# A change to a kernel

A Trainium2 kernel in raw Bass. Each change is traced through the code before it is run; then its result is given, and at the end why.

## The inputs

The reference program's inputs, by name, type and shape:

~~~text
L0_attn_x: float32 [16, 256, 128]
L0_attn_W_q: float32 [128, 1024]
L0_attn_W_k: float32 [128, 1024]
L0_attn_W_v: float32 [128, 1024]
L0_attn_W_o: float32 [1024, 128]
L0_ffn_router_w: float32 [128, 8]
L0_ffn_router_b: float32 [8]
L0_ffn_W1: float32 [8, 128, 64]
L0_ffn_b1: float32 [8, 64]
L0_ffn_W2: float32 [8, 64, 128]
L0_ffn_b2: float32 [8, 128]
L1_attn_W_qkv: float32 [128, 384]
L1_attn_b_qkv: float32 [384]
L1_attn_W_out: float32 [128, 128]
L1_attn_b_out: float32 [128]
L1_attn_rel_emb_k: float32 [129, 8]
L1_attn_rel_emb_v: float32 [129, 8]
L1_ffn_router_w: float32 [128, 8]
L1_ffn_w0_kernel: float32 [8, 128, 688]
L1_ffn_w1_kernel: float32 [8, 128, 688]
L1_ffn_wo_kernel: float32 [8, 688, 128]
~~~

## The kernel

This version passes the check below. Parts that the changes do not touch are left out, as marked.

~~~python
import concourse.bass as bass
from concourse import mybir
from contextlib import ExitStack
F32 = mybir.dt.float32
BF16 = mybir.dt.bfloat16
U32 = mybir.dt.uint32
I32 = mybir.dt.int32
ALU = mybir.AluOpType
ACT = mybir.ActivationFunctionType
AX = mybir.AxisListType
P = 128
B, T, D = 16, 256, 128
NT = B * T // P
# ... lines 14 to 23 left out
class Pool:
# ... lines 25 to 31 left out
    def sb(self, name, shape, dt=F32):
        return self.ctx.enter_context(self.nc.sbuf_tensor(name, shape, dt))
    def ps(self, name, shape=(P, 512), dt=F32):
# ... lines 35 to 56 left out
HC = -(-HID // P)
# ... lines 58 to 64 left out
def front_stage(nc, a, x_all, xnT_all, ident, mask, iota_e, ltri, ones_bf, group_base, one, router, attn_load, attn_loaded, load_tables):
# ... lines 66 to 68 left out
    with Pool(nc) as m:
# ... lines 70 to 115 left out
        with nc.Block() as block:
            @block.sync
            def _(sp):
                x_dram = a["L0_attn_x"].rearrange("b (t p) d -> p (b t) d", p=P)
                for q in range(XL):
                    sp.dma_start(x_all[:, q * TPL:(q + 1) * TPL, :], x_dram[:, q * TPL:(q + 1) * TPL, :]).then_inc(x_in[q], 16)
# ... lines 122 to 136 left out
            def _(pool):
                nc.gpsimd.memset(ident[:, :], 0.0).then_inc(cs, 1)
# ... lines 139 to 150 left out
                nc.gpsimd.tensor_copy(ident_bf[:, :], ident[:, :]).then_inc(cs, 1)
# ... lines 152 to 154 left out
                nc.gpsimd.memset(one[:, :], 1.0).then_inc(cs, 1)
# ... lines 156 to 166 left out
            def _(v):
# ... lines 168 to 173 left out
                for q in range(XL):
                    v.wait_ge(x_in[q], 16)
                    for t in range(q * TPL, (q + 1) * TPL):
                        nc.vector.bn_stats(stats[:, t:t + 1, :], x_all[:, t:t + 1, :]).then_inc(norm_step, 1)
# ... lines 178 to 253 left out
            def _(act):
                act.wait_ge(var_ready, 1)
                nc.scalar.activation(rstd[:, :], rstd[:, :], ACT.Sqrt).then_inc(std_ready, 1)
                for g in range(NG):
                    act.wait_ge(xT_done, g + 1)
                    nc.scalar.activation(xnT_all[:, g * GT:(g + 1) * GT], ps_w[g % 2][:, :], ACT.Copy).then_inc(xT_ready, 1)
# ... lines 260 to 281 left out
            def _(pe):
# ... lines 283 to 295 left out
                def hidden(g, cs):
                    for c in cs:
                        if g > 0:
                            pe.wait_ge(h_ready, (g - 1) * FC0 + c + 1)
                        nc.tensor.matmul(ps_h[c][:, :], w1[:, c, :], xnT_all[:, g * GT:(g + 1) * GT], start=True, stop=True).then_inc(h_done, 1)
# ... lines 301 to 313 left out
                def outputs(g):
# ... lines 315 to 317 left out
                    for j in range(TPG):
                        rows = slice(j * P, (j + 1) * P)
# ... lines 320 to 347 left out
def attn0_stage(nc, a, x_all, xnT_all, xn_all, w_in, w_out, loaded, mask, one, zeros, ident, router, iota_e, ltri, ones_bf,
# ... lines 349 to 353 left out
    slots, skew, rv_dram = a["slots"], a["skew"], a["rv_table"]
    with Pool(nc) as m:
# ... lines 356 to 380 left out
        flat = m.sb("g1flat", [P, 2, NT])
# ... lines 382 to 427 left out
        with nc.Block() as block:
            @block.sync
            def _(sp):
# ... lines 431 to 436 left out
                for c in range(PARTS):
                    for k in range(PARTS):
                        sp.dma_start(rel_st[c * PARTS * HD + k:(c + 1) * PARTS * HD:PARTS, :, :], rparts[k][:, :, :]).then_inc(moved, 16)
# ... lines 440 to 443 left out
                for n, (it, jt, ig) in enumerate(TABLES):
# ... lines 445 to 447 left out
                    sp.dma_start(tabs[:, n, :], src).then_inc(moved, 16)
                sp.wait_ge(xnT_kept, 2)
                sp.dma_start(xnT_all[:, B * T:(B + 2) * T], xnT_all[:, 0:2 * T]).then_inc(to, 16)
# ... lines 451 to 453 left out
            def _(pool):
                def copy_x(b):
                    if b > 1:
                        pool.wait_ge(v_done, (b - 1) * COUPLES)
                    nc.gpsimd.tensor_copy(xb[b % 2][:, :], xnT_all[:, b * T:(b + 1) * T]).then_inc(xb_ready, 1)
# ... lines 459 to 465 left out
                for n in range(2):
                    row = TAB - 1 if n == 0 else 0
# ... lines 468 to 479 left out
                nc.gpsimd.tensor_tensor(pick[:, :], wide[:, 0:GH1], wide[:, GH1:GI], ALU.add).then_inc(pool_made, 1)
# ... lines 481 to 490 left out
            def _(pe):
# ... lines 492 to 528 left out
                def outputs(c):
                    pe.wait_ge(o_ready, c + 1)
                    pe.wait_ge(v_ready, c + 1)
                    rows = [slice(h * DK, (h + 1) * DK) for h in range(2)]
# ... lines 533 to 558 left out
                def positions(g, k):
                    if k == 0:
                        pe.wait_ge(y_added, B if isinstance(g, int) and g == NG - 1 else 2 * g + 3)
# ... lines 562 to 615 left out
            def _(act):
# ... lines 617 to 629 left out
                def keep_xT(b, bb):
                    act.wait_ge(xT_done, b + 1)
                    nc.scalar.activation(xT[bb][:, :], ps_t, ACT.Copy)
                    nc.scalar.activation(xnT_all[:, bass.ds(b * T, T)], ps_t, ACT.Copy).then_inc(xnT_kept, 1)
# ... lines 634 to 660 left out
            def _(v):
# ... lines 662 to 673 left out
                def moments(b):
# ... lines 675 to 677 left out
                    for j in range(2):
                        nc.vector.bn_stats(stats[:, j:j + 1, :], x_all[:, bass.ds(b * 2 + j, 1), :]).then_inc(norm_step, 1)
# ... lines 680 to 708 left out
                def first_choice(g, part):
                    d = d_all[:, bass.ds(g * TPG, TPG), :]
                    if part == 0:
                        v.wait_ge(lg_kept, g * 2 + 2)
                        step(g, 1, nc.vector.reduce_max(mx[:, :], lg[:, :, :], AX.X))
# ... lines 714 to 717 left out
                    else:
                        step(g, 6, nc.vector.tensor_reduce(idx[0][:, :], cand[0][:, :, :], AX.X, ALU.min))
# ... lines 720 to 722 left out
                def second_choice(g):
                    most = m2_all[:, bass.ds(g * TPG, TPG)]
                    step(g, 9, nc.vector.reduce_max(most, rest[:, :, :], AX.X))
# ... lines 726 to 728 left out
                    step(g, 12, nc.vector.tensor_reduce(idx[1][:, :], cand[1][:, :, :], AX.X, ALU.min))
# ... lines 730 to 736 left out
                def sums(g, k):
# ... lines 738 to 740 left out
                    nc.vector.reduce_sum(flat[:, k, bass.ds(g * TPG, TPG)], kept[k][:, :, :], AX.X).then_inc(id_step[k], 1)
                    v.wait_ge(id_step[k], s + 2)
                    nc.vector.reduce_sum(pos[k][:, :], pk[k][:, :, :], AX.X).then_inc(id_step[k], 1)
                def make_ids(g, k):
                    s = g * 7
                    t = bass.ds(g * TPG, TPG)
# ... lines 747 to 749 left out
                    nc.vector.tensor_scalar(gone[k][:, :], flat[:, k, t], -DROPPED, DROPPED, ALU.mult, ALU.add).then_inc(id_step[k], 1)
# ... lines 751 to 753 left out
                    nc.vector.tensor_tensor(real[k][:, :], slot[k][:, :], flat[:, k, t], ALU.mult).then_inc(id_step[k], 1)
                    nc.vector.tensor_tensor(send_ids[:, k, t], slot[k][:, :], gone[k][:, :], ALU.add).then_inc(ids_ready[k], 1)
                    v.wait_ge(id_step[k], s + 7)
                    nc.vector.tensor_copy(slot_ids[:, k, t], real[k][:, :])
# ... lines 758 to 760 left out
                def tables(part):
                    rk, bq, bv, edge_v, e = tin.rk, tin.bq, tin.bv, tin.edge_v, NREL - 1
                    if part == 0:
                        v.wait_ge(tin.loaded, 16 * tin.LOADS)
                        nc.vector.tensor_scalar(bias_q[:, :], bq[:, 0:1], float(HD) ** -0.5, None, ALU.mult)
                        nc.vector.tensor_copy(bias_k[:, :], bq[:, 1:2])
                        tstep(1, nc.vector.tensor_scalar(rpad[:, 0, REL - 1:BAND], rk[:, :], rk[:, e:e + 1], None, ALU.subtract))
                        tstep(2, nc.vector.tensor_scalar(rpad[:, 1, 0:NREL], rk[:, :], rk[:, 0:1], None, ALU.subtract))
                    if part == 1:
                        tstep(3, nc.vector.tensor_copy(rpad[:, 0, 0:REL - 1], rpad[:, 0, REL - 1:REL].to_broadcast([HD, REL - 1])))
                        tstep(4, nc.vector.tensor_copy(rpad[:, 1, NREL:BAND], rpad[:, 1, NREL - 1:NREL].to_broadcast([HD, REL - 1])))
# ... lines 772 to 778 left out
                    if part == 4:
                        for n in range(2):
                            nc.vector.tensor_tensor(bias_v[:, n, :, :], bv[:, :].rearrange("p (h d) -> p h d", h=H1),
                                                    bc(edge_v[:, n, :], 1, H1), ALU.add)
                        tstep(9, nc.vector.memset(fold[:, :, :], 0.0))
                    if part == 5:
                        for q in range(QUAD):
                            ins = nc.vector.tensor_reduce(fold[:, q, q * HD:(q + 1) * HD],
                                                          ident[:, :].rearrange("p (r d) -> p d r", d=HD), AX.X, ALU.add)
# ... lines 788 to 844 left out
                nc.vector.reduce_sum(esum[:, :], d_all[:, :, :], AX.X).then_inc(gate_end, 1)
# ... lines 846 to 848 left out
                nc.vector.tensor_tensor(gates[:, 0, :], esum[:, :], flat[:, 0, :], ALU.mult).then_inc(gate_end, 1)
                nc.vector.tensor_tensor(m2_all[:, :], m2_all[:, :], esum[:, :], ALU.mult).then_inc(gate_end, 1)
                v.wait_ge(gate_end, 4)
                nc.vector.tensor_tensor(gates[:, 1, :], m2_all[:, :], flat[:, 1, :], ALU.mult)
# ... lines 853 to 857 left out
def clear_dram(sp, zeros, slots_dram, skew, zeroed):
# ... lines 859 to 862 left out
    for p in range(0, HP, ZP):
        sp.dma_start(skew[0][:, p:p + ZP, 2 * BAND:2 * PITCH], some).then_inc(zeroed, 16)
        sp.dma_start(skew[1][:, p:p + ZP, 0:2 * (P - 1)], some).then_inc(zeroed, 16)
def ffn1_stage(nc, w0_d, w1_d, wo_d, slots_dram, eo_dram, xn_all, send_ids, sent, ident, x_all, b_out, xnT_all, front, parts, one, bias_q, bias_k,
               band, skew, rel_st):
# ... lines 868 to 873 left out
    UP = slice(P // 2, P // 2 + SHORT)
    VALUE = HID + PAD + SHORT
    with Pool(nc) as m:
# ... lines 877 to 883 left out
        ps_t = m.ps("f1ps_t")
        ps_R = m.ps("f1ps_R", (P, 2, BAND))
        ps_a = [m.ps(f"f1ps_a{i}") for i in range(2)]
        ps_b = [m.ps(f"f1ps_b{i}") for i in range(2)]
        ps_o = [m.ps(f"f1ps_o{i}", (P, GH, D)) for i in range(2)]
# ... lines 889 to 895 left out
        cleared = m.sem("f1cleared")
# ... lines 897 to 899 left out
        with nc.Block() as block:
            @block.sync
            def _(sp):
                def experts(half, r):
                    for i in range(2):
                        e = r * 2 + i
                        g = slice(half * GH, (half + 1) * GH)
                        sp.wait_ge(o_done, up(half * E + e - 1))
                        sp.dma_start(w[i][:, 0:HID], w0_d[bass.ds(e, 1)]).then_inc(loaded[i], 16)
                        sp.dma_start(w[i][:, VALUE:VALUE + full], w1_d[bass.ds(e, 1), :, 0:full]).then_inc(loaded[i], 16)
                        sp.dma_start(w[i][:, HID + PAD:VALUE], w1_d[bass.ds(e, 1), :, full:HID]).then_inc(loaded[i], 16)
                        sp.dma_start(wo[i][:, 0:HC - 1, :], wo_d[bass.ds(e, 1), 0:full].rearrange("a (c p) d -> p (a c) d", p=P)).then_inc(loaded[i], 16)
                        sp.dma_start(wo[i][UP, HC - 1, :], wo_d[bass.ds(e, 1), full:HID]).then_inc(loaded[i], 16)
                        sp.dma_start(xe[i][:, :, :], xs_v[bass.ds(e, 1), :, g, :]).then_inc(loaded[i], 16)
                    if half == 0 and isinstance(r, int):
# ... lines 915 to 917 left out
                sp.wait_ge(cleared, 2)
# ... lines 919 to 925 left out
                sp.wait_ge(front.sm["cleared"], 1)
                for q in range(QUARTERS):
                    send_band(sp, front, band, skew, 0, 0, q)
                for q in range(QUARTERS - 1):
                    fetch_band(sp, front, band, skew, 0, 0, q)
            @block.gpsimd
            def _(pool):
                def experts(half, r):
                    for i in range(2):
                        e = r * 2 + i
                        pool.wait_ge(o_ready, half * E + e + 1)
                        pool.dma_start(eo_v[bass.ds(e, 1), :, half * GH:(half + 1) * GH, :], eo[i][:, :, :]).then_inc(stored[i], 16)
                scatter(nc, slots_dram, xn_all, send_ids, 1, range(NT - 2 * TPG, NT - TPG), sent)
                for k in range(2):
                    scatter(nc, slots_dram, xn_all, send_ids, k, range(NT - TPG, NT), sent)
                split_qk(nc.gpsimd, pool, front, one, 0, front.sm["qk_ready"], 1)
                nc.gpsimd.tensor_tensor(x_all[:, :, :], x_all[:, :, :], bc(b_out[:, :], 1, NT), ALU.add).then_inc(biased, 1)
                split_qk(nc.gpsimd, pool, front, one, 1, front.sm["parts_out"], 16)
                pool.wait_ge(sent[1], 16 * NT)
                for half in range(2):
                    rolled(pool, E // 2, lambda r: experts(half, r))
                pool.wait_ge(biased, 1)
            @block.tensor
            def _(pe):
                def transposes(R, i):
                    pe.wait_ge(loaded[i], (R + 1) * (16 * NL))
                    pe.wait_ge(xT_ready, R * 2 + i)
                    for g in range(GH):
                        ins = nc.tensor.transpose(ps_t[:, g * P:(g + 1) * P], xe[i][:, g, :], ident[:, :])
                    ins.then_inc(xT_done, 1)
                def first_band(hp):
                    pe.wait_ge(front.sm["R_ready"], hp)
                    for n in range(2):
                        ins = nc.tensor.matmul(ps_R[:, n, :], front.stk[0][:, 0, 2 * hp + n, 0:P], rel_st[:, 0, :], start=True, stop=True)
# ... lines 960 to 974 left out
                def step(R, i, last=False, banding=False):
# ... lines 976 to 978 left out
                    for u in range(1, HC):
                        unit(R, i, u, range(2 * u - 2, 2 * u) if banding and u <= HP // 2 else ())
# ... lines 981 to 997 left out
                for n in range(2):
                    multiply_qk(nc, front, ps_o[n][:, :, :].rearrange("p (w j) d -> p w (j d)", w=2), xnT_all, n)
# ... lines 1000 to 1005 left out
            def _(a):
# ... lines 1007 to 1009 left out
                def gelu(R, i, u):
                    q = R * 2 + i
                    to, of = (slice(0, P), slice(0, P)) if u < HC - 1 else (UP, slice(0, SHORT))
# ... lines 1013 to 1015 left out
                def keep_band(hp):
                    a.wait_ge(front.sm["R_done"], hp + 1)
                    nc.scalar.activation(band.Rt[:, hp, :, :], ps_R[:, :, :].rearrange("p n c -> p c n"), ACT.Copy).then_inc(front.sm["R_ready"], 1)
                def step(R, i, last=False, banding=False):
                    q = R * 2 + i
                    for u in range(1, HC):
                        gelu(R, i, u)
                        if banding and u <= HP // 2:
# ... lines 1024 to 1032 left out
                def pair(R):
                    for i in range(2):
                        step(R, i)
                        if isinstance(R, int) and i == 0:
                            keep_qk(nc, a, front, ps_o[1][:, :, :].rearrange("p (w j) d -> p w (j d)", w=2), bias_q, bias_k, 1)
                keep_qk(nc, a, front, ps_o[0][:, :, :].rearrange("p (w j) d -> p w (j d)", w=2), bias_q, bias_k, 0)
# ... lines 1039 to 1044 left out
            def _(v):
                def pair(R):
                    for i in range(2):
                        q = R * 2 + i
                        v.wait_ge(o_done, up(q - 1))
                        for u in range(HC):
                            rows, values = (slice(0, P), ps_b[u % 2]) if u < HC - 1 else (UP, ps_a[u % 2])
                            v.wait_ge(a_ready, q * HC + u + 1)
                            if u < HC - 1:
                                v.wait_ge(b_done, q * (HC - 1) + u + 1)
                            nc.vector.tensor_tensor(hid[i][rows, u, :], ge[rows, u % 2, :], values[rows, :], ALU.mult).then_inc(hid_ready, 1)
                for i in range(2):
                    nc.vector.memset(w[i][:, HID:HID + PAD], 0.0)
# ... lines 1058 to 1065 stand in the diff
    for t in tiles:
        nc.gpsimd.indirect_dma_start(
            out=slots_dram, out_offset=bass.IndirectOffsetOnAxis(ap=send_ids[:, k, t:t + 1], axis=0),
            in_=xn_all[:, t, :], in_offset=None, bounds_check=SLOTS - 1, oob_is_err=False).then_inc(sent[t * 2 // NT], 16)
H1 = 16
HP = H1 // 2
QUARTERS = 4
PQ = HP // QUARTERS
HD = D // H1
REL = 64
NREL = 2 * REL + 1
BAND = P + REL
PITCH = BAND + P - 1
GI = 16
GH1 = GI // 2
PARTS = 3
KS = PARTS * PARTS * HD
QUAD = 4
QW = QUAD * HD
TAB = 2 * T - 1
QSTACK = 16 * PARTS * PARTS
KSTACK = 16 * PARTS
class Attn1Front:
    def __init__(self, m):
# ... lines 1090 to 1094 left out
        self.stk = [m.sb(f"a1stk{i}", [KS, 2, H1, T], BF16) for i in range(2)]
        names = ("loaded xb_ready qk_done qk_ready split parts_out stacked0 stacked1 v_done v_ready R_done R_ready "
                 "stacked_k0 stacked_k1 S_done S_ready P_ready T_done Ta_ready Tv_ready X_done X_ready c_done cT_ready rrep_ready "
                 "rdT_done rdT_ready y_done y_added pool_step vec_step cleared ids_ready rows_in first_added combined").split()
        names += [f"skew_out{q}" for q in range(QUARTERS)]
        names += [f"skew_in{q}" for q in range(QUARTERS)]
        names += ["eo_out0", "eo_out1", "stored"]
        self.sm = {n: m.sem("a1" + n) for n in names}
        self.queries_in = [self.sm["stacked0"], self.sm["stacked1"]]
        self.keys_in = [self.sm["stacked_k0"], self.sm["stacked_k1"]]
def multiply_qk(nc, front, ps_p, xnT_all, n):
    for w in range(2):
        ins = nc.tensor.matmul(ps_p[:, w, :], front.w_in[:, w, :], xnT_all[:, bass.ds(n * T, T)], start=True, stop=True)
    ins.then_inc(front.sm["qk_done"], 1)
def keep_qk(nc, act, front, ps_p, bias_q, bias_k, n):
# ... lines 1110 to 1112 left out
    nc.scalar.activation(qkf[:, 0, :], ps_p[:, 0, :], ACT.Identity, bias=bias_q[:, 0:1], scale=float(HD) ** -0.5)
    nc.scalar.activation(qkf[:, 1, :], ps_p[:, 1, :], ACT.Identity, bias=bias_k[:, 0:1]).then_inc(front.sm["qk_ready"], 1)
def split_qk(ops, eng, front, one, n, free, count):
    sm, prt, low = front.sm, front.prt, front.low
# ... lines 1117 to 1119 left out
    for k in range(PARTS):
        ins = ops.tensor_tensor(prt[:, k, :, :], src[:, :, :], bc(one[:, :].to_broadcast([P, T]), 1, 2), ALU.mult)
# ... lines 1122 to 1132 left out
def stack_queries(sp, front, parts, n, par, cs=range(PARTS)):
# ... lines 1134 to 1139 left out
def stack_keys(sp, front, parts, n, par):
    sp.wait_ge(front.sm["parts_out"], (n + 1) * 16)
    k_rows = parts.rearrange("(h d) k w t -> (d k) w h t", d=HD)
    for c in range(PARTS):
        rows = slice(c * PARTS * HD, (c + 1) * PARTS * HD)
        sp.dma_start(front.stk[par][rows, 1, :, :], k_rows[:, 1, :, :]).then_inc(front.keys_in[par], 16)
class Attn1Band:
# ... lines 1147 to 1165 stand in the diff
        self.rk = m.sb("t1rk", [HD, NREL])
        self.rv = m.sb("t1rv", [1, TAB, HD])
        self.edge_v = m.sb("t1edge_v", [P, 2, HD])
        self.bq = m.sb("t1bq", [P, 2])
        self.bv = m.sb("t1bv", [P, D])
        self.loaded = m.sem("t1loaded")
def load_table_inputs(sp, tin, b_out_sb, rel_k, rel_v, b_qkv, b_out):
    rk, rv, edge_v, bq, bv = tin.rk, tin.rv, tin.edge_v, tin.bq, tin.bv
    def load(dst, src):
        sp.dma_start(dst, src, allow_slow_non_contiguous=True).then_inc(tin.loaded, 16)
    load(rk[:, :], rel_k.rearrange("m d -> d m"))
    lo = T - 1 - REL
    load(rv[:, 0:lo, :], rel_v[0:1, :].unsqueeze(1).to_broadcast([1, lo, HD]))
    load(rv[:, lo:lo + NREL, :], rel_v.unsqueeze(0))
    load(rv[:, lo + NREL:TAB, :], rel_v[NREL - 1:NREL, :].unsqueeze(1).to_broadcast([1, TAB - lo - NREL, HD]))
    for n, row in enumerate((NREL - 1, 0)):
        load(edge_v[:, n, :], rel_v[row, :].partition_broadcast(P))
    load(bq[:, :], b_qkv[0:2 * D].rearrange("(w p) -> p w", p=P))
    load(bv[:, :], b_qkv[2 * D:3 * D].partition_broadcast(P))
# ... lines 1185 to 1191 stand in the diff
    RING = 4
# ... lines 1193 to 1203 stand in the diff
        taker = m.sb("a1taker", [1, HP])
        den = [m.sb(f"a1den{i}", [P, H1]) for i in range(2)]
        rden = m.sb("a1rden", [P, H1])
        rrep = m.sb("a1rrep", [P, H1, HD])
        rdT = m.sb("a1rdT", [P, P])
        cT = m.sb("a1cT", [P, P])
        ps_S = [m.ps(f"a1ps_S{i}", (P, 2, T)) for i in range(2)]
        ps_R = m.ps("a1ps_R", (P, 2, BAND))
        ps_T = [m.ps(f"a1ps_T{i}", (P, 2, 2, P)) for i in range(2)]
        ps_X0 = m.ps("a1ps_X", (P, 4, H1, GH1))
        ps_p = m.ps("a1ps_p", (P, 2, T))
        ps_X = [ps_X0[:, :, :, :], ps_p[:, :, :].rearrange("p n (m h i) -> p (n m) h i", m=2, h=H1)]
        ps_c = m.ps("a1ps_c", (P, 512))
        ctx_ps, rdT_ps, y_ps = ps_c[:, 0:P], ps_c[:, P:2 * P], ps_c[:, 2 * P:3 * P]
        sm = front.sm
        queries_in, keys_in = front.queries_in, front.keys_in
        skew_out = [sm[f"skew_out{q}"] for q in range(QUARTERS)]
        out_v = a["out"].rearrange("b (t p) d -> p (b t) d", p=P)
        skew_in = [sm[f"skew_in{q}"] for q in range(QUARTERS)]
        last = S2 - 1
        def steps(eng, step):
            for r in range(B // 2):
                for i in range(4):
                    step(r, i)
        def tile_of(i):
            i %= 4
            return i % 2, i // 2
        def place(h):
            return h % (2 * RING)
# ... lines 1233 to 1240 stand in the diff
            @block.tensor
            def _(pe):
                def project_qk(n):
                    pe.wait_ge(sm["v_ready"], up(n - 1))
                    pe.wait_ge(sm["X_ready"], up((n - 2) * 8))
                    pe.wait_ge(sm["qk_ready"], n)
                    multiply_qk(nc, front, ps_p, xnT_all, n)
# ... lines 1248 to 1255 left out
                def rel_scores(s, it, par, hp):
                    pe.wait_ge(sm["R_ready"], s * HP + hp)
                    for n in range(2):
                        ins = nc.tensor.matmul(ps_R[:, n, :], stk[par][:, 0, 2 * hp + n, it * P:(it + 1) * P], rel_st[:, it, :],
                                               start=True, stop=True)
                    ins.then_inc(sm["R_done"], 1)
                def key_scores(s, it, par, hp):
                    pe.wait_ge(sm["S_ready"], up(s * H1 + 2 * (hp - 1)))
# ... lines 1264 to 1268 left out
                def transposes(s, k):
                    pe.wait_ge(sm["P_ready"], s * H1 + 2 * k + 2)
                    pe.wait_ge(sm["Ta_ready" if k % 2 == 0 else "Tv_ready"], s * 4 + k // 2)
                    for n in range(2):
                        for jt in range(2):
                            ins = nc.tensor.transpose(ps_T[k % 2][:, n, jt, :], Pm[:, place(2 * k + n), jt * P:(jt + 1) * P], ident[:, :])
                    ins.then_inc(sm["T_done"], 1)
                def rel_values(s, b, it, k):
# ... lines 1277 to 1283 left out
                    for n in range(2):
                        ig = 2 * k + n
                        use = [(t, jt) for t, (i2, jt, g2) in enumerate(TABLES) if (i2, g2) == (it, ig)]
                        for w in range(2):
                            at = ig * GI + w * GH1
                            c = (1 - w) * (P // 2)
                            for half, (t, jt) in enumerate(use):
                                rows, to = slice(half * (P // 2), (half + 1) * (P // 2)), 2 * n + w
                                if len(use) == 1:
                                    rows, to = slice(w * (P // 2), (w + 1) * (P // 2)), n
                                ins = nc.tensor.matmul(ps_X[k % 2][rows, to, :, :], tabs[:, t, c:c + P // 2],
                                                       PT[it][:, jt, :, at:at + GH1], start=True, stop=True)
                    ins.then_inc(sm["X_done"], 1)
                def weigh(s, b, it, q):
# ... lines 1298 to 1300 left out
                    for part in range(2):
                        for g in range(H1 // QUAD):
# ... lines 1303 to 1305 left out
                def folds(s):
                    pe.wait_ge(sm["X_ready"], (s + 1) * 4)
                    for q in range(QUAD):
                        for g in range(H1 // QUAD):
                            ins = nc.tensor.matmul(ctx_ps[g * QW:(g + 1) * QW, :], fold[:, q, :], X[s % 2][:, g * QUAD + q, :],
                                                   start=False, stop=(q == QUAD - 1))
                    ins.then_inc(sm["c_done"], 1)
                def reciprocals(s):
                    pe.wait_ge(sm["rrep_ready"], s + 1)
                    pe.wait_ge(sm["y_added"], s)
                    nc.tensor.transpose(rdT_ps, rrep[:, :, :].rearrange("p h d -> p (h d)"), ident[:, :]).then_inc(sm["rdT_done"], 1)
# ... lines 1317 to 1319 left out
                def step(r, i):
# ... lines 1321 to 1326 left out
                    for hp in range(HP):
# ... lines 1328 to 1335 left out
                        elif behind >= 1:
                            transposes(s - 1, hp + HP - LAG)
# ... lines 1338 to 1353 left out
                for k in range(HP - LAG, HP):
# ... lines 1355 to 1357 left out
                for k in range(4):
                    rel_values(last, B - 1, 1, k)
                for q in range(QUAD):
                    weigh(last, B - 1, 1, q)
                folds(last)
                project_out(last)
            @block.scalar
            def _(act):
# ... lines 1366 to 1372 stand in the diff
                        act.wait_ge(sm["S_ready"], s * H1 + h + 1)
                        nc.scalar.activation(Pm[:, place(h), :], Pm[:, place(h), :], ACT.Exp, bias=nmx[it][:, h:h + 1], scale=-1.0,
                                             accum_out=den[it][:, h:h + 1]).then_inc(sm["P_ready"], 1)
                def keep_rdT(s):
                    act.wait_ge(sm["rdT_done"], s + 1)
                    act.wait_ge(sm["cT_ready"], s)
                    nc.scalar.activation(rdT[:, :], rdT_ps, ACT.Copy).then_inc(sm["rdT_ready"], 1)
                def keep_T(s, it, k):
                    act.wait_ge(sm["T_done"], s * HP + k + 1)
# ... lines 1382 to 1384 left out
                def step(r, i):
# ... lines 1386 to 1388 left out
                    for hp in range(HP):
                        keep_R(s + 1, hp)
                        exponentials(s, it, hp)
                        if hp % 2 == 0:
                            if hp >= LAG:
                                keep_T(s, it, hp - LAG)
                            elif behind >= 1:
                                keep_T(s - 1, 1 - it, hp + HP - LAG)
                        if behind >= 1 and hp == 2:
                            keep_rdT(s - 1)
                        if it == 1 and hp == 1:
                            keep_qk(nc, act, front, ps_p, bias_q, bias_k, r * 2 + par + 2)
                steps(act, step)
                keep_T(last, 1, HP - LAG)
                keep_rdT(last)
            @block.vector
            def _(v):
                def keep_v(n):
                    v.wait_ge(sm["v_done"], n + 1)
                    v.wait_ge(sm["c_done"], n * 2)
                    for tile in range(2):
                        to = vx[:, tile, :, :, :].rearrange("p j (g q) c -> p j g q c", q=QUAD)
                        src = ps_p[:, 0, :].rearrange("p (j g q d) -> p j g q d", j=2, q=QUAD, d=HD)
                        bias = bias_v[:, tile, :, :].rearrange("p (g q) d -> p g q d", q=QUAD)
                        for q in range(QUAD):
                            ins = nc.vector.tensor_tensor(to[:, :, :, q, q * HD:(q + 1) * HD], src[:, :, :, q, :],
                                                          bc(bias[:, :, q, :], 1, 2), ALU.add)
                    ins.then_inc(sm["v_ready"], 1)
                def add_scores(r, i, hp):
# ... lines 1418 to 1424 stand in the diff
                    for n in range(2):
                        h = 2 * hp + n
                        nc.vector.tensor_tensor_reduce(out=Pm[:, place(h), :], in0=ps_S[hp % 2][:, n, :], in1=bias_of(it, hp, n),
                                                       scale=-1.0, scalar=3.0e38, op0=ALU.add, op1=ALU.min,
                                                       accum_out=nmx[it][:, h:h + 1]).then_inc(sm["S_ready"], 1)
                def pick_diagonal(s, k):
# ... lines 1431 to 1433 left out
                    at = slice(k * 2 * GI, (k + 1) * 2 * GI)
                    if one_tile(it, 2 * k):
                        out = X[it][0:P // 2, :, at].rearrange("p h (n w i) -> p w n h i", n=2, w=2)
                        for w in range(2):
                            rows = slice(w * (P // 2), (w + 1) * (P // 2))
                            ins = nc.vector.tensor_tensor(out[:, w], ps_X[k % 2][rows, 0:2, :, :], bc(bc(pick[rows, :], 1, H1), 1, 2),
                                                          ALU.mult)
                    else:
                        out = X[it][:, :, at].rearrange("p h (n i) -> p n h i", n=4)
                        ins = nc.vector.tensor_tensor(out, ps_X[k % 2], bc(bc(pick[:, :], 1, H1), 1, 4), ALU.mult)
# ... lines 1444 to 1449 left out
                def add_y(s):
                    v.wait_ge(sm["y_done"], s + 1)
                    xs = x_all[:, bass.ds(s, 1), :]
                    nc.vector.tensor_tensor(xs, xs, y_ps.unsqueeze(1), ALU.add).then_inc(sm["y_added"], 1)
                def combine(s):
                    v.wait_ge(sm["rows_in"], (s + 1) * 32)
                    v.wait_ge(sm["y_added"], s + 1)
                    xs = x_all[:, bass.ds(s, 1), :]
                    for k in range(2):
                        if k == 1:
                            v.wait_ge(sm["first_added"], s + 1)
                        nc.vector.scalar_tensor_tensor(out=xs, in0=rows[:, k:k + 1, :], scalar=gates[:, k, bass.ds(s, 1)], in1=xs,
                                                       op0=ALU.mult, op1=ALU.add).then_inc(sm["first_added" if k == 0 else "combined"], 1)
                def invert(s, it):
                    v.wait_ge(sm["P_ready"], (s + 1) * H1)
# ... lines 1465 to 1468 left out
                def keep_T(s, it, k):
                    v.wait_ge(sm["T_done"], s * HP + k + 1)
# ... lines 1471 to 1473 left out
                def step(r, i):
# ... lines 1475 to 1477 left out
                    for hp in range(HP):
# ... lines 1479 to 1486 left out
                        if hp % 2 == 1:
                            if hp >= LAG:
                                keep_T(s, it, hp - LAG)
                            elif behind >= 1:
                                keep_T(s - 1, 1 - it, hp + HP - LAG)
                        if hp == 1 and behind >= 2:
                            add_y(s - 2)
                        if behind >= 1 and 3 <= hp < 7:
# ... lines 1495 to 1501 stand in the diff
                divide(last - 1)
                invert(last, 1)
                keep_T(last, 1, HP - 1)
                add_y(last - 1)
# ... lines 1506 to 1511 left out
                v.wait_ge(sm["combined"], 2 * B)
            @block.gpsimd
            def _(pool):
                def copy_x(n):
                    pool.wait_ge(sm["v_done"], n)
                    nc.gpsimd.tensor_copy(xb[:, :], xnT_all[:, bass.ds(n * T, T)]).then_inc(sm["xb_ready"], 1)
                def gather(s):
                    pool.wait_ge(sm["combined"], s)
                    nc.gpsimd.tensor_copy(ids[:, :, :], slot_ids[:, :, bass.ds(s, 1)]).then_inc(sm["ids_ready"], 1)
                    pool.wait_ge(sm["ids_ready"], s + 1)
                    nc.gpsimd.tensor_tensor(pool_taker[:, :], one[:, :], one[:, :], ALU.mult)
                    for k in range(2):
                        nc.gpsimd.indirect_dma_start(
                            out=rows[:, k, :], out_offset=None, in_=a["eo"],
                            in_offset=bass.IndirectOffsetOnAxis(ap=ids[:, k, :], axis=0)).then_inc(sm["rows_in"], 16)
                def step(r, i):
                    it, par = tile_of(i)
                    if it == 1:
                        copy_x(r * 2 + par + 1)
                    if tiles_behind(r, i) >= 2:
                        gather(r * 4 + i - 2)
# ... lines 1533 to 1539 stand in the diff
                steps(pool, step)
                gather(last - 1)
                gather(last)
            @block.sync
            def _(sp):
                def store(s):
                    sp.wait_ge(sm["combined"], s + 1)
                    sp.dma_start(out_v[:, s, :], x_all[:, s, :]).then_inc(sm["stored"], 16)
                def step(r, i):
# ... lines 1549 to 1557 left out
                    send_band(sp, front, band, skew, s + 1, nit, 0)
                    fetch_band(sp, front, band, skew, s, it, 3)
                    fill(1)
                    send_band(sp, front, band, skew, s + 1, nit, 1)
                    fetch_band(sp, front, band, skew, s + 1, nit, 0)
                    fill(2)
                    send_band(sp, front, band, skew, s + 1, nit, 2)
                    fetch_band(sp, front, band, skew, s + 1, nit, 1)
                    if it == 1:
                        sp.wait_ge(queries_in[1 - par], (r + 1 + par) * QSTACK)
                        sp.wait_ge(keys_in[1 - par], (r + 1 + par) * KSTACK)
                        send_parts(sp, front, parts, r * 2 + par + 2)
                    if s >= 3:
# ... lines 1571 to 1583 stand in the diff
def program(nc, a):
    with Pool(nc) as m:
        ident = m.sb("ident", [P, P])
        iota_e = m.sb("iota_e", [P, E])
        ltri = m.sb("ltri", [P, P], BF16)
        ones_bf = m.sb("ones_bf", [P, P], BF16)
        group_base = m.sb("group_base", [P, NT])
        one = m.sb("one", [P, 1])
        router = m.sb("router", [P, 2, E])
        x_all = m.sb("x_all", [P, NT, D])
        xnT_all = m.sb("xnT_all", [P, (B + 2) * T])
        gates = m.sb("gates", [P, 2, NT])
        slot_ids = m.sb("slot_ids", [P, 2, NT], U32)
        bias_q = m.sb("bias_q", [P, 1])
        bias_k = m.sb("bias_k", [P, 1])
        bias_v = m.sb("bias_v", [P, 2, H1, HD])
        rel_st = m.sb("rel_st", [KS, 2, BAND], BF16)
        tabs = m.sb("tabs", [P, len(TABLES), P])
        pick = m.sb("pick", [P, GH1])
        fold = m.sb("fold", [P, QUAD, QW])
        front = Attn1Front(m)
        with Pool(nc) as t:
            b_out = t.sb("t1b_out", [P, D])
            xn_all = t.sb("xn_all", [P, NT, D])
            send_ids = t.sb("send_ids", [P, 2, NT], U32)
            sent = [t.sem(f"sent{i}") for i in range(2)]
            with Pool(nc) as g:
# ... lines 1611 to 1619 left out
                attn_load.append((w_out0[:, :, :], a["L0_attn_W_o"].rearrange("(c p) d -> p c d", p=P)))
                front_stage(nc, a, x_all, xnT_all, ident, mask, iota_e, ltri, ones_bf, group_base, one, router, attn_load, w_loaded,
                            load_tables)
                attn0_stage(nc, a, x_all, xnT_all, xn_all, w_in0, w_out0, w_loaded, mask, one, zeros, ident, router[:, 1, :], iota_e, ltri,
                            ones_bf, group_base, gates, slot_ids, send_ids, sent, tin, front, bias_q, bias_k, bias_v, rel_st, tabs,
                            pick, fold)
            with Pool(nc) as n:
                band = Attn1Band(n)
# ... lines 1628 to 1634 stand in the diff
         "L1_attn_b_out", "L1_attn_rel_emb_k", "L1_attn_rel_emb_v", "L1_ffn_router_w", "L1_ffn_w0_kernel",
         "L1_ffn_w1_kernel", "L1_ffn_wo_kernel"]
def kernel(**inputs):
    import numpy as np
    import concourse.bacc as bacc
# ... lines 1640 to 1642 left out
    for name in NAMES:
        a = np.ascontiguousarray(inputs[name])
        arrays["in_" + name] = a
        aps[name] = nc.dram_tensor("in_" + name, a.shape, mybir.dt.from_np(a.dtype), kind="ExternalInput").ap()
    aps["slots"] = nc.dram_tensor("slots", (SLOTS, D), F32, kind="Internal").ap()
    aps["eo"] = nc.dram_tensor("eo", (SLOTS, D), F32, kind="Internal").ap()
    aps["skew"] = [nc.dram_tensor(f"skew{i}", (P, HP, 2 * PITCH), F32, kind="Internal").ap() for i in range(2)]
    aps["parts"] = nc.dram_tensor("parts", (P, PARTS, 2, T), BF16, kind="Internal").ap()
    aps["rv_table"] = nc.dram_tensor("rv_table", (2, TAB, HD), F32, kind="Internal").ap()
    aps["out"] = nc.dram_tensor("out", (B, T, D), F32, kind="ExternalOutput").ap()
# ... lines 1653 to 1655 left out
~~~

## The check

Each version is built for the chip and then run in the instruction-level simulator with its race detector on. The run must end, and the outputs must be finite and agree with the reference within bounds. A version can fail by a data race, a semaphore race, a deadlock, NaN or inf, wrong values, a read of memory that it has not written, or a refusal by the build. The simulator fills memory that was never written with NaN and refuses most reads of bytes that still belong to an earlier tile. The race detector takes semaphore waits and drains, with what follows from them, as order. Queue order serves between TensorE's matmuls and transposes, except in the row-tile case below; on another engine it does not order a compute instruction's write after an earlier compute instruction's read, whatever the distance. It also counts as data races, when nothing orders them, two engines on one PSUM bank and 32-partition quadrant, reads included; two matmuls from different row tiles of one tiling mode into one bank and quadrant; and two Pool instructions in which different Q7 cores both read or both write the same 16 partitions, the cores being counted from each operand's start partition. A wait on an engine's compute instruction covers its earlier compute instructions. Most reads of SBUF or PSUM bytes last written under another tensor's name are refused, padding included.

## Change 1, to the kernel above

~~~diff
--- before.py
+++ after.py
@@ -1058,8 +1058,8 @@
                     nc.vector.memset(wo[i][:, HC - 1, :], 0.0)
                     nc.vector.memset(hid[i][:, HC - 1, :], 0.0).then_inc(cleared, 1)
                 nc.vector.memset(band.vx[:, :, :, :, :], 0.0)
-                nc.vector.memset(band.Sb[:, :, 0:REL, :], 0.0)
-                nc.vector.memset(band.Sb[:, :, REL + BAND:2 * REL + BAND, :], 0.0).then_inc(front.sm["cleared"], 1)
+                nc.vector.memset(band.Sb[0][0:REL, :, P:T, :], 0.0)
+                nc.vector.memset(band.Sb[0][REL:P, :, BAND:T, :], 0.0).then_inc(front.sm["cleared"], 1)
                 v.wait_ge(cleared, 2)
                 rolled(v, PAIRS1, pair)
 def scatter(nc, slots_dram, xn_all, send_ids, k, tiles, sent):
@@ -1147,19 +1147,26 @@
     def __init__(self, m):
         self.vx = m.sb("a1vx", [P, 2, 2, H1, QW])
         self.Rt = m.sb("a1Rt", [P, HP, BAND, 2])
-        self.Sb = m.sb("a1Sb", [P, HP, 2 * REL + BAND, 2])
+        self.Sb = [m.sb("a1Sb0", [P, HP, T, 2])]
 def send_band(sp, front, band, skew, s, it, q):
     ps = slice(q * PQ, (q + 1) * PQ)
     sp.wait_ge(front.sm["R_ready"], s * HP + (q + 1) * PQ)
-    c0 = 0 if it == 0 else 2 * (P - 1)
-    sp.dma_start(skew[it][:, ps, c0:c0 + 2 * BAND], band.Rt[:, ps, :, :].rearrange("p n c h -> p n (c h)")).then_inc(front.sm[f"skew_out{q}"], 16)
+    for half in range(2):
+        rows = slice(half * REL, (half + 1) * REL)
+        lo, hi = (REL, BAND) if (it, half) == (0, 0) else (0, P) if (it, half) == (1, 1) else (0, BAND)
+        c0 = 2 * lo + (0 if it == 0 else 2 * (P - 1))
+        sp.dma_start(skew[it][rows, ps, c0:c0 + 2 * (hi - lo)], band.Rt[rows, ps, lo:hi, :].rearrange("p n c h -> p n (c h)")).then_inc(front.sm[f"skew_out{q}"], 16)
 def fetch_band(sp, front, band, skew, s, it, q):
     ps = slice(q * PQ, (q + 1) * PQ)
-    sp.wait_ge(front.sm[f"skew_out{q}"], (s + 1) * 16)
+    sp.wait_ge(front.sm[f"skew_out{q}"], (s + 1) * 32)
     flat = skew[it].rearrange("i n c -> (i n c)")
-    sp.dma_start(band.Sb[:, ps, REL:REL + BAND, :].rearrange("p n c h -> p n (c h)"),
-                 bass.AP(flat.tensor, flat.offset + 2 * (q * PQ * PITCH + P - 1),
-                         [[2 * (HP * PITCH - 1), P], [2 * PITCH, PQ], [1, 2 * BAND]])).then_inc(front.sm[f"skew_in{q}"], 16)
+    row = 2 * (HP * PITCH - 1)
+    for half in range(2):
+        rows = slice(half * REL, (half + 1) * REL)
+        lo, hi = (0, P) if (it, half) == (0, 0) else (REL, BAND) if (it, half) == (1, 1) else (0, BAND)
+        sp.dma_start(band.Sb[it][rows, ps, it * REL + lo:it * REL + hi, :].rearrange("p n c h -> p n (c h)"),
+                     bass.AP(flat.tensor, flat.offset + half * REL * row + 2 * (q * PQ * PITCH + P - 1 + lo),
+                             [[row, REL], [2 * PITCH, PQ], [1, 2 * (hi - lo)]])).then_inc(front.sm[f"skew_in{q}"], 16)
 class TableInputs:
     LOADS = 1 + 3 + 2 + 2 + 1
     def __init__(self, m):
@@ -1185,7 +1192,7 @@
     load(b_out_sb[:, :], b_out.partition_broadcast(P))
 TABLES = [(it, jt, ig) for it in range(2) for ig in range(P // GI)
           for jt in range(2) if jt == it or (ig >= REL // GI if it == 0 else ig < REL // GI)]
-def attn1_stage(nc, front, band, x_all, xnT_all, a, gates, slot_ids, ident, one, bias_q, bias_k, bias_v, rel_st, tabs, pick, fold):
+def attn1_stage(nc, front, band, xn_all, x_all, xnT_all, a, gates, slot_ids, ident, one, bias_q, bias_k, bias_v, rel_st, tabs, pick, fold):
     skew, parts = a["skew"], a["parts"]
     S2 = 2 * B
     LAG = 2
@@ -1193,11 +1200,12 @@
     with Pool(nc) as m:
         w_in, w_out, prt, stk = front.w_in, front.w_out, front.prt, front.stk
         xb = m.sb("a1xb", [P, T])
+        band.Sb.append(m.sb("a1Sb1", [P, HP, T, 2]))
         vx, Rt, Sb = band.vx, band.Rt, band.Sb
         Pm = m.sb("a1Pm", [P, 2 * RING, T])
         nmx = [m.sb(f"a1nmx{i}", [P, H1]) for i in range(2)]
         PT = [m.sb(f"a1PT{i}", [P, 2, H1, P]) for i in range(2)]
-        X = [m.sb(f"a1X{i}", [P, H1, P]) for i in range(2)]
+        X = [xn_all[:, i * H1:(i + 1) * H1, :] for i in range(2)]
         ids = m.sb("a1ids", [P, 2, 1], U32)
         rows = m.sb("a1rows", [P, 2, D])
         pool_taker = m.sb("a1pool_taker", [P, 1])
@@ -1233,8 +1241,7 @@
         def one_tile(it, ig):
             return sum((i2, g2) == (it, ig) for i2, jt, g2 in TABLES) == 1
         def bias_of(it, hp, n):
-            c0 = REL * (1 - it)
-            return Sb[:, hp, c0:c0 + T, n]
+            return Sb[it][:, hp, :, n]
         def tiles_behind(r, i):
             return min(2, r * 4 + i)
         with nc.Block() as block:
@@ -1366,7 +1373,7 @@
                 def keep_R(s, hp):
                     act.wait_ge(sm["R_done"], s * HP + hp + 1)
                     if hp % PQ == 0:
-                        act.wait_ge(skew_in[hp // PQ], s * 16)
+                        act.wait_ge(skew_in[hp // PQ], s * 32)
                     nc.scalar.activation(Rt[:, hp, :, :], ps_R[:, :, :].rearrange("p n c -> p c n"), ACT.Copy).then_inc(sm["R_ready"], 1)
                 def exponentials(s, it, hp):
                     for h in (2 * hp, 2 * hp + 1):
@@ -1418,7 +1425,7 @@
                     s = r * 4 + i
                     it, par = tile_of(i)
                     if hp % PQ == 0:
-                        v.wait_ge(skew_in[hp // PQ], (s + 1) * 16)
+                        v.wait_ge(skew_in[hp // PQ], (s + 1) * 32)
                     v.wait_ge(sm["S_done"], s * HP + hp + 1)
                     v.wait_ge(sm["T_done"], up(s * HP + hp + 1 - RING))
                     nc.vector.memset(taker[:, hp:hp + 1], 0.0)
@@ -1495,7 +1502,7 @@
                             pick_diagonal(s - 1, hp - 3)
                         if hp == 7 and behind >= 2:
                             combine(s - 2)
-                v.wait_ge(sm["cleared"], 1)
+                v.wait_ge(sm["cleared"], 2)
                 for it in range(2):
                     nc.vector.memset(X[it][P // 2:P, :, it * (P // 2):(it + 1) * (P // 2)], 0.0)
                 steps(v, step)
@@ -1533,7 +1540,8 @@
                     if it == 1:
                         split_qk(nc.gpsimd, pool, front, one, r * 2 + par + 2, sm["parts_out"], (r * 2 + par + 2) * 16)
                 pool.wait_ge(sm["loaded"], 16 * 3)
-                pool.wait_ge(sm["cleared"], 1)
+                nc.gpsimd.memset(Sb[1][REL:P, :, 0:P, :], 0.0)
+                nc.gpsimd.memset(Sb[1][0:REL, :, 0:REL, :], 0.0).then_inc(sm["cleared"], 1)
                 copy_x(0)
                 for i in range(2):
                     pool.wait_ge(sm[f"eo_out{i}"], 16 * E)
@@ -1571,13 +1579,14 @@
                         store(s - 3)
                     send_band(sp, front, band, skew, s + 1, nit, 3)
                     fetch_band(sp, front, band, skew, s + 1, nit, 2)
+                sp.wait_ge(sm["cleared"], 2)
                 steps(sp, step)
                 sp.wait_ge(queries_in[0], (B // 2 + 1) * QSTACK)
                 sp.wait_ge(keys_in[0], (B // 2 + 1) * KSTACK)
                 sp.wait_ge(sm["parts_out"], (B + 2) * 16)
                 for q in range(QUARTERS - 1):
-                    sp.wait_ge(skew_in[q], (2 * B + 1) * 16)
-                sp.wait_ge(skew_out[3], (2 * B + 1) * 16)
+                    sp.wait_ge(skew_in[q], (2 * B + 1) * 32)
+                sp.wait_ge(skew_out[3], (2 * B + 1) * 32)
                 for s in range(S2 - 3, S2):
                     store(s)
                 sp.wait_ge(sm["stored"], S2 * 16)
@@ -1628,7 +1637,7 @@
                 ffn1_stage(nc, a["L1_ffn_w0_kernel"], a["L1_ffn_w1_kernel"], a["L1_ffn_wo_kernel"], a["slots"], a["eo"],
                            xn_all, send_ids, sent, ident, x_all, b_out, xnT_all, front, a["parts"], one, bias_q, bias_k,
                            band, a["skew"], rel_st)
-                attn1_stage(nc, front, band, x_all, xnT_all, a, gates, slot_ids, ident, one, bias_q, bias_k, bias_v, rel_st, tabs, pick,
+                attn1_stage(nc, front, band, xn_all, x_all, xnT_all, a, gates, slot_ids, ident, one, bias_q, bias_k, bias_v, rel_st, tabs, pick,
                             fold)
 NAMES = ["L0_attn_x", "L0_attn_W_q", "L0_attn_W_k", "L0_attn_W_v", "L0_attn_W_o", "L0_ffn_router_w", "L0_ffn_router_b",
          "L0_ffn_W1", "L0_ffn_b1", "L0_ffn_W2", "L0_ffn_b2", "L1_attn_W_qkv", "L1_attn_b_qkv", "L1_attn_W_out",
~~~

### Trace

1. Hunks in order.
- ffn1 vector: memsets now zero `Sb[0][0:REL, :, P:T]` and `Sb[0][REL:P, :, BAND:T]`; `cleared` +1.
- `Attn1Band`: `Sb` becomes a list, `a1Sb0` [128, 8, 256, 2].
- `send_band`: two DMAs, one per partition half; `skew_out{q}` +32 per call.
- `fetch_band`: waits `(s + 1) * 32`; two DMAs into `Sb[it]`; `skew_in{q}` +32.
- `attn1_stage`: takes `xn_all`, allocates `a1Sb1`, `X[i]` becomes a view of `xn_all`.
- `bias_of`: `Sb[it][:, hp, :, n]`.
- `keep_R`, `add_scores`: `skew_in` waits times 32.
- Vector start: `cleared >= 2`.
- Pool start: `pool.wait_ge(sm["cleared"], 1)` removed; two memsets of `Sb[1]`, `cleared` +1.
- Sync: `cleared >= 2` before `steps`; tail waits times 32.
- `program`: passes `xn_all`.

2. Constants. REL 64, BAND 192, PITCH 319, HP 8, PQ 2, NT 32, T 256. `row` = 2·(8·319−1) = 5102.

3. Coverage of `Sb[0]` (it = 0). Half 0: fetch columns 0..127, memset 128..255. Half 1: fetch 0..191, memset 192..255. All 256 columns are written under `a1Sb0`, and fetch and memset ranges are disjoint. The old `bias_of` took columns 64..319 of the wide tile: band 0..191, then 64 zeros. The layout matches except rows 0..63, columns 128..191, which become zeros.

4. Coverage of `Sb[1]`. Half 0: fetch 64..255, memset 0..63. Half 1: lo, hi = 64, 192, fetch 128..255, memset 0..127. Complete. The old view was 64 zeros, then the band; rows 64..127, columns 64..127 become zeros.

5. Are the new zeros right? Row i, fetch position j reads pitch column c = 127 + j − i (pairs).
- it = 0: band at c 0..191, `clear_dram` zeros at 192..318. Rows 0..63, j 128..191: c from 192 to 318, all zeros. Equal to the old values.
- it = 1: zeros at c 0..126, band at 127..318. Rows 64..127, j 0..63: c from 0 to 126, zeros. Equal again.

6. Does the trimmed send leave fetched DRAM unwritten?
- (0,0): sends c 64..191. The fetch reads rows 0..63, j 0..127: c 64..254, band or zeros.
- (0,1): sends c 0..191, reads c 0..254.
- (1,0): sends c 127..318, reads rows 0..63, j 0..191: c 64..318.
- (1,1): sends band 0..127, c 127..254. Reads rows 64..127, j 64..191: lowest 127+64−127 = 64, highest 127+191−64 = 254. The bound is met exactly.
Offset for half 1: `half * REL * row` gives row 64 with its shift of −64. No column falls below 0 or above 318.

7. Semaphore counts. Both DMAs of a call share a semaphore, and every wait is a multiple of 32. ffn1 sends q 0..3 and fetches q 0..2 for s = 0. Step s fetches (s, 3) and (s+1, 0..2) and sends (s+1, 0..3). After s = 31: 33 sends per quarter and 33 fetches for q < 3, 33·32 = `(2 * B + 1) * 32`. Could `skew_in >= (s+1)·32` be met by a later call's increments? Fetch s+1 of q waits `skew_out`, whose send waits `R_ready`, and `keep_R(s+1)` waits `skew_in >= (s+1)*32` first. The order of calls is unchanged, so the next call cannot fill the count. `keep_R`'s wait also covers the read of `Rt` by send s, through the fetch's `skew_out` wait. The ffn1 lines 1024 to 1032 and sync lines 1549 to 1557 are left out.

8. Overwrite of `Sb[it]` against `add_scores` reads. Fetch (s+1, q) now lands in the other tile, last read at step s−1. The chain: `keep_R(s+1, 2q+1)` follows `exponentials(s, it, 2q)` on ScalarE, which waited `S_ready` for step s; that covers all vector work of step s−1. The `R_ready` wait then orders the fetch. The split lengthens the distance.

9. `cleared`. The first increment is in the ffn1 block, the second in the attn1 block. In ffn1 `sp.wait_ge(front.sm["cleared"], 1)` can be met by the vector increment alone, since the Pool one comes in a later block. In attn1 both waits ask for 2, the sum. The first fetch into `Sb[1]` is in step 0, after `sp.wait_ge(sm["cleared"], 2)`; vector reads follow its own wait. The wait on the second memset covers the first. Pool reaches the memsets after `loaded` alone, so no cycle arises. The removed Pool wait covered vector memsets of `vx` and `Sb` from the earlier block; the printed Pool code of attn1 touches neither `vx` nor `Sb[0]`.

10. `X` on `xn_all`. Shape [128, 16, 128] per view, tiles 0..31, matching [P, H1, P]. The name stays `xn_all`, so old bytes are legal to read. The last readers are the ffn1 scatters; `pool.wait_ge(sent[1], 16 * NT)` covers tiles 16..31 and the block ends after it. The waits for `sent[0]` are left out. `pick_diagonal` and the memsets write what they wrote in the fresh `a1X` tiles, which passed the unwritten-read rule, so `folds` reads no stale entry.

11. Space. Removed: 2·8192 for `X`, 20480 for old `Sb`. Added: 2·16384. Net −4096 bytes per partition.

12. The two new Pool memsets are neighbours on GpSimd. First: `Sb[1][REL:P, :, 0:P, :]`, start partition 64. Second: `Sb[1][0:REL, :, 0:REL, :]`, start partition 0. No wait stands between them; only the second carries `then_inc`. The partitions are disjoint: 64..127 and 0..63. With cores counted from each operand's start partition, both use cores 0..3: core 0 writes 64..79, then 0..15. Do different cores write the same 16 partitions in these two? No 16-partition group is shared, so this pair is clean.

13. The same rule against other Pool instructions. The first memset gives partitions 64..79 to core 0. The next Pool writes are `copy_x(0)`: `nc.gpsimd.tensor_copy(xb[:, :], xnT_all[...])`, start 0, where core 4 writes partitions 64..79. Its wait `pool.wait_ge(sm["v_done"], 0)` is met at once and orders nothing after the memsets; Pool never waits on `cleared` now. The rule as stated names the same 16 partitions, not the same bytes: cores 0 and 4 both write 64..79 with only the second memset between them. The Trainium skill, GPSIMD Engine Reference, warns that consecutive Pool instructions are no barrier, each core moving on once its own share is done. Cores 4..7 have no share in either memset as counted, so core 4 can begin the copy while core 0 still writes 64..79. Nothing printed orders the pair.

14. Weighing. Coverage, values, counts and space close. The one open place is step 13: the memset at start partition 64 against `copy_x(0)`, unordered on every schedule since the `cleared` wait left Pool. If the detector demands overlapping bytes, the version passes; by the rule as stated, a data race at the start of attn1 is forecast.

Verdict before the run: it fails with a data race (chance of passing: 35 in 100).

### Result

The version failed with a data race.

~~~text
RaceCondition: Serialization hazard (Pool instruction with Q7 core 0 writing SBUF partitions 64-79 then Pool instruction with Q7 core 4 writing SBUF partitions 64-79): the earlier instruction is Pool instruction #152 and engine Pool is only synchronized with Pool instructions through #151 when the current instruction issues; two Q7 cores both reading, or both writing, the same 16 SBUF partitions at the same time can corrupt data and hang the Pool engine (seen on trn2 hardware). Make the Pool engine wait for the earlier instruction's completion before it issues the current one.
Earlier instruction:
I-17477 :  PL Memset wait:S[a1loaded]>=48 out=[dt.float32@a1Sb1_set+262144:[[4096, 64], [512, 8], [1, 256]]] mode=Const constant=0 
Current instruction:
I-17480 :  PL TensorCopy wait:S[a1v_done]>=0 out=[dt.float32@a1xb_set:[[256, 128], [1, 256]]] in=[dt.float32@xnT_all_set:[[4608, 128], [1, 256]]]  update:S[a1xb_ready]++1
~~~

## Trying a fix

Step 13 found it: instruction #152, I-17477, is the `Sb[1][REL:P, :, 0:P, :]` memset, and I-17480 is `copy_x(0)`. The repair must put the memset's completion before the copy; `cleared` at 2 does, since the second memset's increment covers the first.

~~~diff
--- before.py
+++ after.py
@@ -1543,4 +1543,5 @@
                 nc.gpsimd.memset(Sb[1][REL:P, :, 0:P, :], 0.0)
                 nc.gpsimd.memset(Sb[1][0:REL, :, 0:REL, :], 0.0).then_inc(sm["cleared"], 1)
+                pool.wait_ge(sm["cleared"], 2)
                 copy_x(0)
                 for i in range(2):
~~~

The count 2 needs the ffn1 vector memsets and both Pool memsets, all issued before this wait, so the copy starts after them and no cycle arises. No total or buffer changes. The risk is a later fault that the early stop hid: the split band transfers, the `Sb` pair, or `X` on `xn_all`, whose `sent[0]` wait is not printed. The printed chains for these close, so a pass is likely. Chance of passing: 86 in 100.

The patched version passed the check.

The run confirms that one wait for `cleared` at 2 clears the Pool hazard, and that the band transfers, the `Sb` pair and `X` on `xn_all` pass together; no hunk was tested alone, and nothing ran on a chip. It is a real cure. It gives up any overlap of `copy_x(0)` with the memsets. "The printed chains for these close" claims too much: the `sent[0]` wait is not printed, so that part was a guess.

## Why change 1 failed

The deciding rule comes from the check: Q7 cores are counted from each operand's start partition, and two different cores that both write the same 16 partitions need a completion wait or an explicit drain between them, even for different tensors. In the passing kernel no printed Pool write starting at partition 64 preceded this copy. The message reports the hazard as seen on trn2 hardware, where it can corrupt data and hang the engine.

The trace in hindsight. Step 13 decided it. Step 14 is false in "unordered on every schedule since the `cleared` wait left Pool": the removed wait asked for 1, which the ffn1 vector increment already met, so keeping it would not have ordered the memset. A new wait was missing.

The result settles step 14's doubt: the detector needs no overlapping bytes. Steps 7 and 10 rested partly on left-out lines; the patched version leaves that code alone and passed, so those doubts close in the simulator.

To carry over. When a change adds a Pool instruction, compare it with the earlier and later Pool instructions, not just its direct neighbours, counting cores from each operand's start partition. Where different cores both read or both write the same 16 partitions, check that Pool waits for the earlier instruction's completion before it issues the later one; a wait for a count of 0, or for a count that an earlier block has already met, does not order the pair.
